# A change to a kernel

A Trainium2 kernel in raw Bass. Each change is traced through the code before it is run; then its result is given, and at the end why.

## The inputs

The reference program's inputs, by name, type and shape:

~~~text
L0_attn_x: float32 [8, 512, 128]
L0_attn_Wq: float32 [128, 128]
L0_attn_bq: float32 [128]
L0_attn_Wk: float32 [128, 128]
L0_attn_bk: float32 [128]
L0_attn_Wv: float32 [128, 128]
L0_attn_bv: float32 [128]
L0_attn_temperature: float32 [16, 1, 1]
L0_ffn_wqkv: float32 [2, 128, 1536]
L0_ffn_q_scale: float32 [2, 64]
L0_ffn_k_scale: float32 [2, 64]
L0_ffn_wo: float32 [2, 512, 128]
L0_ffn_ln_g: float32 [2, 128]
L0_ffn_ln_b: float32 [2, 128]
L0_ffn_w1: float32 [2, 128, 682]
L0_ffn_b1: float32 [2, 682]
L0_ffn_w2: float32 [2, 341, 128]
L0_ffn_b2: float32 [2, 128]
L0_c: float32 [8, 128]
L0_wmod: float32 [128, 768]
~~~

## The kernel

This version passes the check below. Parts that the changes do not touch are left out, as marked.

~~~python
from contextlib import ExitStack
import numpy as np
import concourse.bass as bass
from concourse import mybir
F32 = mybir.dt.float32
F32R = mybir.dt.float32r
BF16 = mybir.dt.bfloat16
ALU = mybir.AluOpType
ACT = mybir.ActivationFunctionType
AX = mybir.AxisListType
P = 128
B, T, D = 8, 512, 128
J = T // P
HA, DA = 16, 8
HQ = 4
L = 2
H, DH, W = 8, 64, 64
INNER = H * DH
PAIRS = H // 2
NW = T // W
# ... lines 21 to 26 left out
EXP_LN = "natural_log_exp_and_others"
# ... lines 28 to 30 left out
NG = len(GROUPS)
STEPS = 2 * NG
# ... lines 33 to 41 left out
STREAMS = 2
B_BANKS = 4
AT_UNITS = [(p, g) for p in range(PAIRS) for g in range(2)]
NU = len(AT_UNITS)
PT_LAG, AV_LAG = 2, 3
# ... lines 47 to 49 left out
def bank_uses():
    out = [("x2T",)]
    for l in range(L):
# ... lines 53 to 56 left out
        for n in range(NU + AV_LAG):
            for name, lag in (("sim", 0), ("pT", PT_LAG), ("av", AV_LAG)):
                if 0 <= n - lag < NU:
                    out.append((name, l, n - lag))
        out += [("wo", l), ("tok", l), ("lnT", l)]
        out += [(name, l, c) for name in ("gate", "up") for c in range(3)] + [("w2", l)]
    return out + [("yT",)]
# ... lines 64 to 95 stand in the diff
            return stack.enter_context(nc.sbuf_tensor(name, shape, dt))
        def sb(name, shape, dt=F32):
            return tensor_in(ctx, name, shape, dt)
        def sem(name):
            return ctx.enter_context(nc.semaphore(name))
        def sems(name, n=STREAMS):
            return [sem(f"{name}{s}") for s in range(n)]
        wqkv1_sb = sb("wqkv1_sb", [D, 3, D])
        wq_sb, wk_sb, wv_sb = (wqkv1_sb[:, n, :] for n in range(3))
        wqkv_sb = sb("wqkv_sb", [D, L, 3 * INNER])
# ... lines 106 to 117 left out
        rot = sb("rot", [P, L, J, 2, 2, DH])
        gate_bc = sb("gate_bc", [P, 2, B, D])
        mod_col = sb("mod_col", [D, B, 4])
        cT = sb("cT", [D, 2, B])
        ident = sb("ident", [P, P])
# ... lines 123 to 129 stand in the diff
            stats, mv = sa("stats", [P, J, 6]), sa("mv", [P, J, 2])
# ... lines 131 to 137 stand in the diff
            rz = sa("rz", [P, E_RING, HQ])
            E = sa("E", [P, E_RING, HQ, T])
            kf = sa("kf", [P, 2, J, D])
# ... lines 141 to 146 left out
        def each(name, shape, dt=F32):
            return [sb(f"{name}{s}", shape, dt) for s in range(STREAMS)]
# ... lines 149 to 153 left out
        hs = each("hs", [D, T])
# ... lines 155 to 159 left out
        qk = [w[:, :].rearrange("p (i w n) -> p i w n", i=J, w=2) for w in work]
        v_al = each("v_al", [P, J, INNER])
        v_sh = [w[:, J * INNER:].rearrange("p (i n) -> p i n", i=J) for w in work]
        oT = [w[:, 0:PAIRS * T].rearrange("p (c t) -> p c t", c=PAIRS) for w in work]
        hn = [w[:, 0:T].rearrange("p (i n) -> p i n", i=J) for w in work]
        h2T = [w[:, T:2 * T] for w in work]
        gel = [[w[:, n * T:(n + 1) * T] for n in (2, 3, 0)] for w in work]
# ... lines 167 to 172 stand in the diff
        slots = []
        banks = []
        with ExitStack() as p_ctx:
            for n in range(SLOTS):
                slots.append(p_ctx.enter_context(nc.psum_tensor(f"slot{n}", [P, 2, 512], F32)))
            PREP_BANK = p_ctx.enter_context(nc.psum_tensor("prep_bank", [P, 512], F32))
            O_BANK = p_ctx.enter_context(nc.psum_tensor("o_bank", [P, 512], F32))
        for n in range(STREAMS * B_BANKS):
            banks.append(ctx.enter_context(nc.psum_tensor(f"bank{n}", [P, 512], F32)))
        k_scr = nc.dram_tensor("k_scr", (HQ, HQ, 4, DA, T), F32)
        v_scr = nc.dram_tensor("v_scr", (HQ, HQ, 4, DA, T), F32)
# ... lines 184 to 187 left out
        s_gates, s_gated = sem("s_gates"), sem("s_gated")
        s_chain = sem("s_chain")
        s_qbd = sem("s_qbd")
        x_first, x_loaded = sem("x_first"), sem("x_loaded")
        a_full, a_free = sems("a_full", SLOTS), sems("a_free", SLOTS)
        p_full, p_free = sem("p_full"), sem("p_free")
        ln_chain, split_chain = sem("ln_chain"), sem("split_chain")
        a_var, a_log, a_rstd = sem("a_var"), sem("a_log"), sem("a_rstd")
# ... lines 196 to 202 stand in the diff
        o_read = sem("o_read")
        x2_ready = sem("x2_ready")
        b_full = [sems(f"b_full{s}_", B_BANKS) for s in range(STREAMS)]
        b_free = [sems(f"b_free{s}_", B_BANKS) for s in range(STREAMS)]
        b_chain = sems("b_chain")
        x2_var, x2_log, x2_rstd = sems("x2_var"), sems("x2_log"), sems("x2_rstd")
        b_var, b_log, b_rstd = sems("b_var"), sems("b_log"), sems("b_rstd")
# ... lines 210 to 220 stand in the diff
        max2 = sems("max2")
        rz2_ready = sems("rz2_ready")
        pr_ready = sems("pr_ready")
# ... lines 224 to 230 stand in the diff
            passed(pe, a_free[n % SLOTS], b * SLOT_USES[n % SLOTS] + n // SLOTS)
            return slots[n % SLOTS], a_full[n % SLOTS]
# ... lines 233 to 256 left out
        def b_see(eng, s, k, step):
            m, n = b_at(step)
            eng.wait_ge(b_full[s][m], k * B_PER[m] + n + 1)
            return banks[B_BANKS * s + m], b_free[s][m]
# ... lines 261 to 283 left out
        def _(sp):
            def load(dst, src, s=s_w):
                sp.dma_start(dst, src).then_inc(s, 16)
# ... lines 287 to 304 stand in the diff
                sp.dma_start(v_sh[s][0:W, 1:J, :], v_al[s][W:P, 0:J - 1, :]).then_inc(v_shifted[s], 16)
# ... lines 306 to 316 stand in the diff
            load(rows[:], rows_in_.partition_broadcast(P), s_first)
            load(wqkv1_sb[:], wqkv1, s_first)
            for b in range(1, B):
# ... lines 320 to 325 stand in the diff
            load(w1_sb[:], w1)
            load(w2_sb[:], w2)
            sp.wait_ge(s_mask_done, 1)
            load(mask[W:P], mask[0:W], s_mask_both)
            a_parts(1, 1)
            for i in range((B - 2) // 2):
# ... lines 332 to 345 stand in the diff
        def _(pool):
            pool.memset(ident[:], 0.0).then_inc(s_ident, 1)
# ... lines 348 to 351 left out
            pool.tensor_copy(ident_h[:], ident[:]).then_inc(s_ident, 1)
            pool.memset(mask[0:W], 0.0).then_inc(s_mask, 1)
            pool.wait_ge(s_mask, 1)
            pool.affine_select(out=mask[0:W], in_=mask[0:W], compare_op=ALU.is_ge, fill=MASKED, base=0,
                               pattern=[[0, 5], [1, 2 * W]], channel_multiplier=-1).then_inc(s_mask, 1)
            pool.wait_ge(s_mask, 2)
            pool.affine_select(out=mask[0:W], in_=mask[0:W], compare_op=ALU.is_ge, fill=MASKED, base=W,
# ... lines 359 to 366 stand in the diff
                if g == 0:
                    pool.wait_ge(q_copied, b + 1)
                if j >= QZ_SLOTS:
                    passed(pool, av_done, b * NG + g - QZ_SLOTS + 1)
                pool.tensor_tensor(qz[:, hh, j % QZ_SLOTS, :, DA * hh:DA * hh + DA],
                                   qT[:, par, j, :].rearrange("p (q h d) -> p q h d", q=HQ, h=HQ)[:, :, hh, :],
                                   rz[:, g % E_RING, :].unsqueeze(2).broadcast_to([P, HQ, DA]),
# ... lines 374 to 408 stand in the diff
            a_batch(0, 0)
            for i in range((B - 2) // 2):
                a_batch(2 * i + 1, 1)
# ... lines 412 to 425 stand in the diff
            act.wait_ge(s_c, 32)
            act.activation(cT[:, 0, :], c_col, ACT.Exp, scale=-1.0).then_inc(s_silexp, 1)
            def a_rsqrt(b):
# ... lines 429 to 431 left out
                act.activation(rstd0[:], logs[:], ACT.Exp, scale=-0.5).then_inc(a_rstd, 1)
            def a_modulate(b):
                stand(act)
                bank = p_see(act, b, "xT")
                act.activation(hT[:], bank[:].rearrange("p (j n) -> p j n", j=J), ACT.Identity,
                               scale=mod_col[:, b, 0:1], bias=mod_col[:, b, 1:2]).then_inc(p_free, 1)
# ... lines 438 to 453 left out
            def b_rsqrt(s, k, l):
                act.wait_ge(b_var[s], k * L + l + 1)
                act.activation(logs2[s][:], var2[s][:], ACT.Ln).then_inc(b_log[s], 1)
                act.wait_ge(b_log[s], k * L + l + 1)
                act.activation(rstd02[s][:], logs2[s][:], ACT.Exp, scale=-0.5).then_inc(b_rstd[s], 1)
            def b_enter_rsqrt(s, k):
                act.wait_ge(x2_var[s], k + 1)
                act.activation(logs1[s][:], var1[s][:], ACT.Ln).then_inc(x2_log[s], 1)
                act.wait_ge(x2_log[s], k + 1)
                act.activation(rstd1[s][:], logs1[s][:], ACT.Exp, scale=-0.5).then_inc(x2_rstd[s], 1)
            def b_enter(s, k):
                y_rows = y[s][:].rearrange("f (p j) -> f j p", j=J)
                stand(act)
                bank, free = b_see(act, s, k, ("x2T",))
                b = 2 * k + s
                act.activation(y_rows, bank[:].rearrange("p (j n) -> p j n", j=J), ACT.Identity,
                               scale=mod_col[:, b, 2:3], bias=mod_col[:, b, 3:4]).then_inc(free, 1)
            def b_shift(s, k, l, half):
                y_done(act, s, k, l, half)
                act.activation(hs[s][0:W, :], y[s][0:W, :], ACT.Copy).then_inc(hs_low[s], 1)
            def b_square(s, k, l, n):
                i, w = divmod(n, 2)
# ... lines 476 to 495 stand in the diff
            def b_exp(s, k, l, u):
                bank, free = b_see(act, s, k, ("sim", l, u))
                act.wait_ge(max2[s], (k * L + l) * NU + u + 1)
# ... lines 499 to 504 left out
            def b_probsT(s, k, l, u):
                bank, free = b_see(act, s, k, ("pT", l, u))
# ... lines 507 to 510 left out
                act.activation(prT[s][:, u % 2], bank[:].rearrange("p (w n) -> p w n", w=4),
                               ACT.Copy).then_inc(free, 1)
            def b_ln(s, k, l):
                bank, free = b_see(act, s, k, ("lnT", l))
                act.activation(h2T[s], bank[:], ACT.Identity, scale=lng_col[l], bias=lnb_col[l]).then_inc(free, 1)
# ... lines 516 to 548 stand in the diff
                    if prep:
# ... lines 550 to 560 left out
            for i in range((B - 2) // 2):
                a_batch(2 * i + 1, 1)
# ... lines 563 to 576 stand in the diff
                state = [0, 0]
# ... lines 578 to 586 left out
            s_start, s_link, _ = chained(s_chain, 0)
# ... lines 588 to 590 left out
            def b_link_of(s, k):
                def link(ins):
                    b_links[s] += 1
                    ins.then_inc(b_chain[s], 1)
                    dve.wait_ge(b_chain[s], k * B_CHAIN + b_links[s])
                return link
# ... lines 597 to 649 left out
            def newton(v, r, t, link):
                link(dve.scalar_tensor_tensor(t, v, -0.5, r, ALU.mult, ALU.mult))
                link(dve.tensor_tensor(t, t, r, ALU.mult))
                return dve.scalar_tensor_tensor(r, t, 1.5, r, ALU.add, ALU.mult)
# ... lines 654 to 700 left out
            def b_enter_var(s, k):
                var_of(x_sb[:, 2 * k + s], stats1[s], mv1[s], var1[s][:], b_link_of(s, k), x2_var[s])
            def b_enter_normalize(s, k):
                dve.wait_ge(x2_rstd[s], k + 1)
                link = b_link_of(s, k)
                link(newton(var1[s][:], rstd1[s][:], tmp1[s][:], link))
                normalize(xn2[s], x_sb[:, 2 * k + s], mv1[s], rstd1[s]).then_inc(xn2_ready[s], 1)
            def b_shift(s, k, l, half):
                y_done(dve, s, k, l, half)
# ... lines 710 to 725 stand in the diff
                                  .broadcast_to([P, H, 2, 32]), ALU.mult).then_inc(free, 1)
                dve.tensor_reduce(ss[s][:, i, w, :], sq[s][:, n % 2, :].rearrange("p (h d) -> p h d", h=H),
                                  AX.X, ALU.add).then_inc(ss_ready[s], 1)
# ... lines 729 to 743 stand in the diff
                dve.tensor_copy(q_bd[s][W:P, :, 2 * i:2 * i + 2, 1, :],
                                bank[:].rearrange("p (c w t) -> p c w t", c=PAIRS, w=2)[W:P]).then_inc(free, 1)
            def b_pad_v(s, k, l):
                b_see(dve, s, k, ("kT", l, J - 1))
                dve.memset(v_sh[s][0:W, 0, :], 0.0).then_inc(v_pad[s], 1)
            def b_max(s, k, l, u):
                bank, _ = b_see(dve, s, k, ("sim", l, u))
                dve.tensor_reduce(neg2[s][:, u, :], bank[:].rearrange("p (w n) -> p w n", w=4), AX.X, ALU.max,
                                  negate=True).then_inc(max2[s], 1)
            def b_sums(s, k, l, u):
                b_done(dve, s, k, ("sim", l, u))
                dve.reciprocal(rz2[s][:, u, :], z2[s][:, u, :]).then_inc(rz2_ready[s], 1)
            def b_heads_out(s, k, l, u):
                p, g = AT_UNITS[u]
                bank, free = b_see(dve, s, k, ("av", l, u))
                dve.tensor_copy(oT[s][:, p, 4 * W * g:4 * W * (g + 1)], bank[:, 0:4 * W]).then_inc(free, 1)
            def b_residual(s, k, l):
                bank, free = b_see(dve, s, k, ("wo", l))
                y_read(dve, s, k, l, 0)
                dve.tensor_tensor(y[s][:], bank[:], y[s][:], ALU.add).then_inc(free, 1)
            def b_ln_var(s, k, l):
                bank, _ = b_see(dve, s, k, ("tok", l))
                var_of(bank[:].rearrange("p (j f) -> p j f", j=J), stats2[s], mv2[s], var2[s][:],
                       b_link_of(s, k), b_var[s])
# ... lines 768 to 773 left out
            def b_up(s, k, l, c):
                bank, free = b_see(dve, s, k, ("up", l, c))
                b_done(dve, s, k, ("gate", l, c))
                dve.scalar_tensor_tensor(up[s][c][0:CH[c]], bank[0:CH[c]], b1_col[l][0][c],
                                         gel[s][c][0:CH[c]], ALU.add, ALU.mult).then_inc(free, 1)
            def b_down(s, k, l):
                bank, free = b_see(dve, s, k, ("w2", l))
                y_read(dve, s, k, l, 1)
                dve.scalar_tensor_tensor(y[s][:], bank[:], b2_col[l], y[s][:], ALU.add, ALU.add).then_inc(free, 1)
            def b_out(s, k):
                b = 2 * k + s
                bank, free = b_see(dve, s, k, ("yT",))
                dve.tensor_tensor(gated[s], bank[:].rearrange("p (j f) -> p j f", j=J),
                                  gate_bc[:, 1, b, :].unsqueeze(1).broadcast_to([P, J, D]),
                                  ALU.mult).then_inc(free, 1)
# ... lines 789 to 832 stand in the diff
                if n >= WEIGH_LAG + 1 and (n - WEIGH_LAG - 1) % 2 == 0:
# ... lines 834 to 863 left out
            a_step(B - 1, STEPS + 1)
            a_residual(B - 1)
            a_over(dve)
# ... lines 867 to 880 stand in the diff
            pe.wait_ge(s_sil, 1)
# ... lines 882 to 908 left out
            def a_scores(b, par, n):
# ... lines 910 to 921 stand in the diff
                pe.wait_ge(qz_ready, b * NG + g + 1)
                if g == 0:
                    passed(pe, o_read, b)
# ... lines 925 to 927 left out
                last.then_inc(av_done, 1)
# ... lines 929 to 949 left out
            def b_enter(s, k):
                pe.wait_ge(xn2_ready[s], k + 1)
                bank, full = b_take(pe, s, k, ("x2T",))
# ... lines 953 to 973 stand in the diff
                bank, full = b_take(pe, s, k, ("sim", l, u), *tiles)
                pe.matmul(bank[:], ident_h[:], mask[:, 2 * W * g:2 * W * (g + 4)],
# ... lines 976 to 981 left out
            def b_probsT(s, k, l, u):
                pe.wait_ge(pr_ready[s], (k * L + l) * NU + u + 1)
                bank, full = b_take(pe, s, k, ("pT", l, u))
# ... lines 985 to 1013 left out
            def b_ln_out(s, k, l):
                bank, full = b_take(pe, s, k, ("lnT", l), ("tok", l))
                for i in range(J):
                    last = pe.transpose(bank[:, P * i:P * (i + 1)], hn[s][:, i, :], ident[:])
                last.then_inc(full, 1)
            def b_hidden(s, k, l, c, a):
                bank, full = b_take(pe, s, k, (("up", "gate")[a], l, c), ("lnT", l))
                o = a * HID + P * c
                pe.matmul(bank[0:CH[c]], w1_sb[:, l, o:o + CH[c]], h2T[s], start=True, stop=True).then_inc(full, 1)
            def b_down(s, k, l):
                bank, full = b_take(pe, s, k, ("w2", l))
# ... lines 1025 to 1027 left out
                last.then_inc(full, 1)
            def b_leave(s, k):
                y_rows = y[s][:].rearrange("f (p j) -> f j p", j=J)
                bank, full = b_take(pe, s, k, ("yT",), ("w2", L - 1))
# ... lines 1032 to 1065 stand in the diff
            pe.wait_ge(s_first, 16 * 2)
            a_project_q(0)
# ... lines 1068 to 1077 left out
            a_batch(B - 1, 1, prep=False)
            for g in (NG - 2, NG - 1):
                a_values(B - 1, g)
# ... lines 1081 to 1095 stand in the diff
    cols[:, 0] = a["attn_bq"]
# ... lines 1097 to 1126 left out
    scale = base[None, :].astype(np.float32) ** power[:, None]
    scale = np.concatenate([scale, scale], -1).astype(np.float64)
# ... lines 1129 to 1134 left out
def kernel(**inputs):
# ... lines 1136 to 1139 left out
    for name, a in laid_out(inputs).items():
        a = np.ascontiguousarray(a)
        arrays[f"in_{name}"] = a
        args.append(nc.dram_tensor(f"in_{name}", a.shape, mybir.dt.from_np(a.dtype), kind="ExternalInput").ap())
# ... lines 1144 to 1147 left out
~~~

## The check

Each version is built for the chip and then run in the instruction-level simulator with its race detector on. The run must end, and the outputs must be finite and agree with the reference within bounds. A version can fail by a data race, a semaphore race, a deadlock, NaN or inf, wrong values, a read of memory that it has not written, or a refusal by the build. The simulator fills memory that was never written with NaN and refuses most reads of bytes that still belong to an earlier tile. The race detector takes semaphore waits and drains, with what follows from them, as order. Queue order serves between TensorE's matmuls and transposes, except in the row-tile case below; on another engine it does not order a compute instruction's write after an earlier compute instruction's read, whatever the distance. It also counts as data races, when nothing orders them, two engines on one PSUM bank and 32-partition quadrant, reads included; two matmuls from different row tiles of one tiling mode into one bank and quadrant; and two Pool instructions in which different Q7 cores both read or both write the same 16 partitions, the cores being counted from each operand's start partition. A wait on an engine's compute instruction covers its earlier compute instructions. Most reads of SBUF or PSUM bytes last written under another tensor's name are refused, padding included.

## Change 1, to the kernel above

~~~diff
--- before.py
+++ after.py
@@ -64,32 +64,19 @@
 B_USES = bank_uses()
 B_USE = {s: i for i, s in enumerate(B_USES)}
 B_PER = [len(range(k, len(B_USES), B_BANKS)) for k in range(B_BANKS)]
-def layer_steps():
-    out = [(("var",), 3.0), (("enter",), 4.0)]
-    for l in range(L):
-        out.append((("shift", l, 0), 1.5))
-        out += [(("rotate", l, n), 2.9) for n in range(2 * J)]
-        out.append((("norm", l), 2.0))
-        out += [(("scale", l, i), 1.5) for i in range(J)]
-        out += [(("heads", l, i), 1.7) for i in range(J)]
-        out.append((("pad", l), 0.3))
-        out += [(("attend", l, u), 2.9) for u in range(NU + AV_LAG)]
-        out += [(("wo", l), 2.5), (("shift", l, 1), 1.5), (("token", l), 3.0), (("ln", l), 3.0)]
-        out += [(("gate", l), 4.0), (("up", l), 3.0), (("down", l), 2.5)]
-    return out + [(("out",), 4.0)]
-def interleaved():
-    steps, at = [], 0.0
-    for step, length in layer_steps():
-        steps.append((at, step))
-        at += length
-    lag = at / (2 * L)
-    head = [step for t, step in steps if t < lag]
-    x = [(t - lag, 0, 0, step) for t, step in steps if t >= lag]
-    x_next = [(t + at - lag, 0, 1, step) for t, step in steps if t < lag]
-    y = [(t, 1, 0, step) for t, step in steps]
-    body = sorted(x + x_next + y, key=lambda e: e[0])
-    return head, [(s, ahead, step) for _, s, ahead, step in body]
-HEAD, BODY = interleaved()
+HEAD = {"PE": 0, "DVE": 0, "ACT": 0, "POOL": 0, "SP": 0}
+BODY = {n: "x" * g + "y" * g for n, g in {'PE': 110, 'DVE': 99, 'ACT': 86, 'POOL': 48, 'SP': 3}.items()}
+def merge(streams, order):
+    for c in order:
+        next(streams["xy".index(c)])
+def last_pass(engine):
+    left = BODY[engine].count("x") - HEAD[engine]
+    out = ""
+    for c in BODY[engine]:
+        if c == "y" or left > 0:
+            out += c
+            left -= c == "x"
+    return out
 def build(nc, x, wmod, wqkv1, wqkv, wo, w1, w2, cols_in, rows_in_, rotary, out):
     with ExitStack() as ctx:
         def tensor_in(stack, name, shape, dt=F32):
@@ -123,7 +110,6 @@
         ident_h = sb("ident_h", [P, P], BF16)
         mask = sb("mask", [P, 5 * 2 * W], BF16)
         x_sb = sb("x_sb", [P, B, J, D])
-        q_bd = [sb(f"q_bd{s}", [P, PAIRS, NW, 2, W]) for s in range(STREAMS)]
         with ExitStack() as a_ctx:
             def sa(name, shape, dt=F32):
                 return tensor_in(a_ctx, name, shape, dt)
@@ -131,7 +117,7 @@
             var_e, logs, rstd0, tmp4 = (sa(n, [P, J]) for n in ("var_e", "logs", "rstd0", "tmp4"))
             qT = sa("qT", [D, 2, J, P])
             hi, lo = sa("hi", [P, 2, J, D], F32R), sa("lo", [P, 2, J, D], F32R)
-            k_rows = sa("k_rows", [P, 2, HQ, T], F32R)
+            k_rows = sa("k_rows", [P, HQ, HQ, T], F32R)
             v_rows = sa("v_rows", [P, 2, HQ, T], F32R)
             neg_max = sa("neg_max", [P, STEPS, 2])
             z = sa("z", [P, STEPS, 2])
@@ -167,6 +153,7 @@
         up = [[w[:, (4 + n) * T:(5 + n) * T] for n in range(3)] for w in work]
         ss, rn, nt, nlog = (each(n, [P, J, 2, H]) for n in ("ss", "rn", "nt", "nlog"))
         kT = each("kT", [P, PAIRS, W + T])
+        q_bd = each("q_bd", [P, PAIRS, NW, 2, W])
         neg2, z2, rz2 = (each(n, [P, NU, 4]) for n in ("neg2_", "z2_", "rz2_"))
         prT = each("prT", [P, 2, 4, P])
         gated = [p[:, 0] for p in prT]
@@ -196,7 +183,9 @@
         xn_ready = sem("xn_ready")
         hT_ready = sem("hT_ready")
         q_copied = sem("q_copied")
-        parts_ready, parts_out, rows_in = sem("parts_ready"), sem("parts_out"), sem("rows_in")
+        parts_ready, parts_out = sem("parts_ready"), sem("parts_out")
+        v_in, k_in = sem("v_in"), sems("k_in", HQ)
+        k_zero = sem("k_zero")
         max_ready = sem("max_ready")
         rz_ready, qz_ready = sem("rz_ready"), sem("qz_ready")
         av_done = sem("av_done")
@@ -210,11 +199,10 @@
         xn2_ready = sems("xn2_ready")
         hs_low, hs_up = sems("hs_low"), sems("hs_up")
         sq_ready = sems("sq_ready")
-        k_copied, k_cos = sems("k_copied"), sems("k_cos")
         rot_sum = sems("rot_sum")
         ss_ready = sems("ss_ready")
         ss_all, ss_log, ss_rsqrt, rn_ready = sems("ss_all"), sems("ss_log"), sems("ss_rsqrt"), sems("rn_ready")
-        q_ready, k_ready = sems("q_ready"), sems("k_ready")
+        qk_ready = sems("qk_ready")
         q_low = sems("q_low")
         v_pad = sems("v_pad")
         v_shifted = sems("v_shifted")
@@ -224,7 +212,7 @@
         out_ready = sems("out_ready")
         stored = sems("stored")
         credited = (a_free + b_free[0] + b_free[1] + rot_sum + ss_ready + stored
-                    + [p_free, parts_out, rows_in, av_done, o_read])
+                    + [p_free, parts_out, v_in, av_done, o_read] + k_in)
         def passed(eng, s, n):
             eng.wait_ge(s, n + 1)
         def a_take(pe, b, n):
@@ -287,18 +275,22 @@
             def a_load(b, s):
                 sp.dma_start(x_sb[:, b], x[b].rearrange("(p j) f -> p j f", j=J)).then_inc(s, 16)
             def a_parts(b, par):
-                if isinstance(b, int) and b == 0:
-                    sp.wait_ge(parts_ready, 1)
-                passed(sp, rows_in, b * 16 * 2)
+                passed(sp, v_in, b * 16)
+                for hh in range(HQ):
+                    passed(sp, k_in[hh], b * 16)
                 for n, (scr, parts) in enumerate(((k_scr, (hi, hi, lo, lo)), (v_scr, (hi, lo, hi, lo)))):
                     sp.wait_ge(parts_ready, b * 2 + n + 1)
                     for t, part in enumerate(parts):
                         sp.dma_start(scr[:, :, t].rearrange("q h d s -> (q h) d s"),
                                      part[:, n].rearrange("p j f -> p (j f)").bitcast(F32)).then_inc(parts_out, 16)
                 passed(sp, parts_out, b * 16 * 8 + 16 * 8)
-                for scr, dst in ((k_scr, k_rows), (v_scr, v_rows)):
-                    sp.dma_start(dst[:, par].bitcast(F32),
-                                 scr[:].rearrange("q h t d s -> (h t d) q s")).then_inc(rows_in, 16)
+                sp.dma_start(v_rows[:, par].bitcast(F32),
+                             v_scr[:].rearrange("q h t d s -> (h t d) q s")).then_inc(v_in, 16)
+                for hh in range(HQ):
+                    if not (isinstance(b, int) and b == 0):
+                        sp.wait_ge(max_ready, b * STEPS - STEPS + (hh + 1) * (STEPS // HQ))
+                    sp.dma_start(k_rows[32 * hh:32 * hh + 32, hh].bitcast(F32),
+                                 k_scr[:, hh].rearrange("q t d s -> (t d) q s")).then_inc(k_in[hh], 16)
             def b_shift_v(s, k, l):
                 b_done(sp, s, k, ("kT", l, J - 1))
                 sp.dma_start(v_sh[s][W:P, :, :], v_al[s][0:W, :, :]).then_inc(v_shifted[s], 16)
@@ -306,11 +298,15 @@
             def b_store(s, k):
                 sp.wait_ge(out_ready[s], k + 1)
                 sp.dma_start(out[2 * k + s].rearrange("(p j) f -> p j f", j=J), gated[s]).then_inc(stored[s], 16)
-            def b_step(s, k, name, *at):
-                if name == "pad":
-                    b_shift_v(s, k, *at)
-                if name == "out":
-                    b_store(s, k)
+            now = [0] * STREAMS
+            def b_stream(s):
+                while True:
+                    for l in range(L):
+                        b_shift_v(s, now[s], l)
+                        yield
+                    b_store(s, now[s])
+                    now[s] = now[s] + 1
+                    yield
             load(cols[:], cols_in, s_c)
             load(wmod_sb, wmod, s_c)
             a_load(0, x_first)
@@ -320,6 +316,7 @@
                 a_load(b, x_loaded)
             for l in range(L):
                 load(rot[:, l], rotary, s_rot)
+            sp.wait_ge(k_zero, 1)
             a_parts(0, 0)
             load(wqkv_sb[:], wqkv)
             load(wo_sb[:], wo)
@@ -332,14 +329,13 @@
                 a_parts(2 * i + 2, 0)
                 a_parts(2 * i + 3, 1)
             a_over(sp)
-            for step in HEAD:
-                b_step(0, 0, *step)
+            streams = [b_stream(s) for s in range(STREAMS)]
+            merge(streams, "x" * HEAD["SP"])
             for k in range(B // STREAMS - 1):
-                for s, ahead, step in BODY:
-                    b_step(s, k + ahead if ahead else k, *step)
-            for s, ahead, step in BODY:
-                if not ahead:
-                    b_step(s, B // STREAMS - 1, *step)
+                now[:] = [k, k]
+                merge(streams, BODY["SP"])
+            now[:] = [B // STREAMS - 1] * STREAMS
+            merge(streams, last_pass("SP"))
             for s in range(STREAMS):
                 passed(sp, stored[s], 16 * (B // STREAMS))
         @block.gpsimd
@@ -359,8 +355,7 @@
                                pattern=[[0, 5], [-1, 2 * W]], channel_multiplier=1).then_inc(s_mask, 1)
             pool.wait_ge(s_mask, 3)
             pool.memset(mask[0:W, 0:W], MASKED).then_inc(s_mask_done, 1)
-            for s in range(STREAMS):
-                pool.memset(q_bd[s][:], 0.0).then_inc(s_qbd, 1)
+            pool.memset(k_rows[:].bitcast(F32), 0.0).then_inc(k_zero, 1)
             def a_weigh(b, par, g):
                 hh, j = GROUPS[g]
                 pool.wait_ge(rz_ready, b * NG + g + 1)
@@ -374,35 +369,37 @@
                                    ALU.mult).then_inc(qz_ready, 1)
             def b_rotary(s, k, l, n):
                 i, w = divmod(n, 2)
-                if w:
-                    done = (k * L + l) * J + i + 1
-                    pool.wait_ge(k_copied[s], done)
-                    v = qk[s][:, i, 1].rearrange("p (h d) -> p h d", h=H)
-                    pool.tensor_tensor(v, v, rot[:, l, i, 1, 0, :].unsqueeze(1).broadcast_to([P, H, DH]),
-                                       ALU.mult).then_inc(k_cos[s], 1)
-                    pool.wait_ge(k_cos[s], done)
                 b_done(pool, s, k, ("qk"[w], l, i))
                 pool.tensor_tensor(qk[s][:, i, w, :], qk[s][:, i, w, :], sinp[s][:, n % 2, :],
                                    ALU.add).then_inc(rot_sum[s], 1)
-            def b_scale_k(s, k, l, i):
-                if i == 0:
+            def b_scale(s, k, l, n):
+                i, w = divmod(n, 2)
+                if n == 0:
                     pool.wait_ge(rn_ready[s], k * L + l + 1)
                     passed(pool, rot_sum[s], (k * L + l + 1) * 2 * J)
-                v = qk[s][:, i, 1].rearrange("p (h d) -> p h d", h=H)
-                pool.tensor_tensor(v, v, rn[s][:, i, 1, :].unsqueeze(2).broadcast_to([P, H, DH]),
-                                   ALU.mult).then_inc(k_ready[s], 1)
+                v = qk[s][:, i, w].rearrange("p (h d) -> p h d", h=H)
+                pool.tensor_tensor(v, v, rn[s][:, i, w, :].unsqueeze(2).broadcast_to([P, H, DH]),
+                                   ALU.mult).then_inc(qk_ready[s], 1)
             def b_probs(s, k, l, u):
                 pool.wait_ge(rz2_ready[s], (k * L + l) * NU + u + 1)
                 pool.tensor_tensor(pr[s][:, u % PR_SLOTS], pr[s][:, u % PR_SLOTS],
                                    rz2[s][:, u, :].unsqueeze(2).broadcast_to([P, 4, 2 * W]),
                                    ALU.mult).then_inc(pr_ready[s], 1)
-            def b_step(s, k, name, *at):
-                if name == "rotate":
-                    b_rotary(s, k, *at)
-                if name == "scale":
-                    b_scale_k(s, k, *at)
-                if name == "attend" and at[1] < NU:
-                    b_probs(s, k, *at)
+            now = [0] * STREAMS
+            def b_stream(s):
+                while True:
+                    for l in range(L):
+                        for n in range(2 * J):
+                            b_rotary(s, now[s], l, n)
+                            yield
+                        for n in range(2 * J):
+                            b_scale(s, now[s], l, n)
+                            yield
+                        for u in range(NU):
+                            b_probs(s, now[s], l, u)
+                            if (l, u) == (L - 1, NU - 1):
+                                now[s] = now[s] + 1
+                            yield
             def a_batch(b, par):
                 for g in range(NG):
                     a_weigh(b, par, g)
@@ -412,14 +409,15 @@
                 a_batch(2 * i + 2, 0)
             a_batch(B - 1, 1)
             a_over(pool)
-            for step in HEAD:
-                b_step(0, 0, *step)
+            for s in range(STREAMS):
+                pool.memset(q_bd[s][:], 0.0).then_inc(s_qbd, 1)
+            streams = [b_stream(s) for s in range(STREAMS)]
+            merge(streams, "x" * HEAD["POOL"])
             for k in range(B // STREAMS - 1):
-                for s, ahead, step in BODY:
-                    b_step(s, k + ahead if ahead else k, *step)
-            for s, ahead, step in BODY:
-                if not ahead:
-                    b_step(s, B // STREAMS - 1, *step)
+                now[:] = [k, k]
+                merge(streams, BODY["POOL"])
+            now[:] = [B // STREAMS - 1] * STREAMS
+            merge(streams, last_pass("POOL"))
         @block.scalar
         def _(act):
             act.preload_act_table_set(EXP_LN)
@@ -476,20 +474,22 @@
                 bank, _ = b_see(act, s, k, ("qk"[w], l, i))
                 passed(act, ss_ready[s], (k * L + l) * 2 * J + max(n - 1, 0))
                 act.activation(sq[s][:, n % 2], bank[:], ACT.Square).then_inc(sq_ready[s], 1)
-                if w:
-                    act.activation(qk[s][:, i, 1, :], bank[:], ACT.Copy).then_inc(k_copied[s], 1)
-                    bank, free = b_see(act, s, k, ("v", l, i))
-                    act.activation(v_al[s][:, i, :], bank[:], ACT.Copy).then_inc(free, 1)
+            def b_values(s, k, l, i):
+                bank, free = b_see(act, s, k, ("v", l, i))
+                act.activation(v_al[s][:, i, :], bank[:], ACT.Copy).then_inc(free, 1)
             def b_norm(s, k, l):
                 act.wait_ge(ss_all[s], k * L + l + 1)
                 act.activation(nlog[s][:], ss[s][:], ACT.Ln).then_inc(ss_log[s], 1)
                 act.wait_ge(ss_log[s], k * L + l + 1)
                 act.activation(rn[s][:], nlog[s][:], ACT.Exp, scale=-0.5).then_inc(ss_rsqrt[s], 1)
             def b_heads(s, k, l, i):
+                if i == 0:
+                    act.wait_ge(s_qbd, s + 1)
                 bank, _ = b_see(act, s, k, ("qT", l, i))
                 act.activation(q_bd[s][0:W, :, 2 * i:2 * i + 2, 0, :],
                                bank[:].rearrange("p (c w t) -> p c w t", c=PAIRS, w=2)[0:W],
                                ACT.Copy).then_inc(q_low[s], 1)
+            def b_keys(s, k, l, i):
                 bank, free = b_see(act, s, k, ("kT", l, i))
                 act.activation(kT[s][:, :, W + P * i:W + P * i + P], bank[:].rearrange("p (c t) -> p c t", c=PAIRS),
                                ACT.Copy).then_inc(free, 1)
@@ -516,33 +516,48 @@
             def b_gelu(s, k, l, c):
                 bank, free = b_see(act, s, k, ("gate", l, c))
                 act.activation(gel[s][c][0:CH[c]], bank[0:CH[c]], ACT.Gelu, bias=b1_col[l][1][c]).then_inc(free, 1)
-            def b_step(s, k, name, *at):
-                if name == "var":
-                    b_enter_rsqrt(s, k)
-                if name == "enter":
-                    b_enter(s, k)
-                if name == "shift":
-                    b_shift(s, k, *at)
-                if name == "rotate":
-                    b_square(s, k, *at)
-                if name == "norm":
-                    b_norm(s, k, *at)
-                if name == "heads":
-                    b_heads(s, k, *at)
-                if name == "attend":
-                    l, u = at
-                    if u < NU:
-                        b_exp(s, k, l, u)
-                    if PT_LAG <= u < NU + PT_LAG:
-                        b_probsT(s, k, l, u - PT_LAG)
-                if name == "token":
-                    b_rsqrt(s, k, *at)
-                if name == "ln":
-                    b_ln(s, k, *at)
-                if name == "gate":
-                    for c in range(3):
-                        b_gelu(s, k, *at, c)
-                    act.preload_act_table_set(EXP_LN)
+            now = [0] * STREAMS
+            def b_stream(s):
+                while True:
+                    b_enter_rsqrt(s, now[s])
+                    yield
+                    b_enter(s, now[s])
+                    yield
+                    for l in range(L):
+                        b_shift(s, now[s], l, 0)
+                        yield
+                        for n in range(2 * J):
+                            b_square(s, now[s], l, n)
+                            yield
+                            if n % 2:
+                                b_values(s, now[s], l, n // 2)
+                                yield
+                        b_norm(s, now[s], l)
+                        yield
+                        for i in range(J):
+                            b_heads(s, now[s], l, i)
+                            yield
+                            b_keys(s, now[s], l, i)
+                            yield
+                        for u in range(NU + PT_LAG):
+                            if u < NU:
+                                b_exp(s, now[s], l, u)
+                                yield
+                            if u >= PT_LAG:
+                                b_probsT(s, now[s], l, u - PT_LAG)
+                                yield
+                        b_shift(s, now[s], l, 1)
+                        yield
+                        b_rsqrt(s, now[s], l)
+                        yield
+                        b_ln(s, now[s], l)
+                        yield
+                        for c in range(3):
+                            b_gelu(s, now[s], l, c)
+                        act.preload_act_table_set(EXP_LN)
+                        if l == L - 1:
+                            now[s] = now[s] + 1
+                        yield
             def a_batch(b, par, prep=True):
                 for n in range(STEPS):
                     a_exp(b, n)
@@ -563,14 +578,13 @@
                 a_batch(2 * i + 2, 0)
             a_batch(B - 1, 1, False)
             a_over(act)
-            for step in HEAD:
-                b_step(0, 0, *step)
+            streams = [b_stream(s) for s in range(STREAMS)]
+            merge(streams, "x" * HEAD["ACT"])
             for k in range(B // STREAMS - 1):
-                for s, ahead, step in BODY:
-                    b_step(s, k + ahead if ahead else k, *step)
-            for s, ahead, step in BODY:
-                if not ahead:
-                    b_step(s, B // STREAMS - 1, *step)
+                now[:] = [k, k]
+                merge(streams, BODY["ACT"])
+            now[:] = [B // STREAMS - 1] * STREAMS
+            merge(streams, last_pass("ACT"))
         @block.vector
         def _(dve):
             def chained(s, per):
@@ -710,16 +724,12 @@
                 dve.tensor_copy(hs[s][W:P, 1:T], y[s][W:P, 0:T - 1]).then_inc(hs_up[s], 1)
             def b_rotate(s, k, l, n):
                 i, w = divmod(n, 2)
-                if w:
-                    dve.wait_ge(k_copied[s], (k * L + l) * J + i + 1)
-                    bank, free = b_see(dve, s, k, ("k", l, i))
-                else:
-                    dve.wait_ge(sq_ready[s], (k * L + l) * 2 * J + n + 1)
-                    bank, free = b_see(dve, s, k, ("q", l, i))
-                    dve.tensor_tensor(qk[s][:, i, 0, :].rearrange("p (h d) -> p h d", h=H),
-                                      bank[:].rearrange("p (h d) -> p h d", h=H),
-                                      rot[:, l, i, 0, 0, :].unsqueeze(1).broadcast_to([P, H, DH]), ALU.mult)
+                bank, free = b_see(dve, s, k, ("qk"[w], l, i))
+                dve.tensor_tensor(qk[s][:, i, w, :].rearrange("p (h d) -> p h d", h=H),
+                                  bank[:].rearrange("p (h d) -> p h d", h=H),
+                                  rot[:, l, i, w, 0, :].unsqueeze(1).broadcast_to([P, H, DH]), ALU.mult)
                 passed(dve, rot_sum[s], (k * L + l) * 2 * J + max(n - 1, 0))
+                dve.wait_ge(sq_ready[s], (k * L + l) * 2 * J + n + 1)
                 dve.tensor_tensor(sinp[s][:, n % 2, :].rearrange("p (h a r) -> p h a r", h=H, a=2),
                                   bank[:].rearrange("p (h a r) -> p h a r", h=H, a=2)[:, :, ::-1, :],
                                   rot[:, l, i, w, 1, :].rearrange("p (a r) -> p a r", a=2).unsqueeze(1)
@@ -729,15 +739,9 @@
             def b_norm(s, k, l):
                 passed(dve, ss_ready[s], (k * L + l + 1) * 2 * J)
                 dve.tensor_scalar(ss[s][:], ss[s][:], NORM_MIN2, SHIFT2, ALU.max, ALU.mult).then_inc(ss_all[s], 1)
-            def b_scale(s, k, l, i):
-                if i == 0:
-                    dve.wait_ge(ss_rsqrt[s], k * L + l + 1)
-                    newton(ss[s][:], rn[s][:], nt[s][:], b_link_of(s, k)).then_inc(rn_ready[s], 1)
-                    dve.wait_ge(rn_ready[s], k * L + l + 1)
-                passed(dve, rot_sum[s], (k * L + l) * 2 * J + 2 * i + 1)
-                v = qk[s][:, i, 0].rearrange("p (h d) -> p h d", h=H)
-                dve.tensor_tensor(v, v, rn[s][:, i, 0, :].unsqueeze(2).broadcast_to([P, H, DH]),
-                                  ALU.mult).then_inc(q_ready[s], 1)
+            def b_rnorm(s, k, l):
+                dve.wait_ge(ss_rsqrt[s], k * L + l + 1)
+                newton(ss[s][:], rn[s][:], nt[s][:], b_link_of(s, k)).then_inc(rn_ready[s], 1)
             def b_heads(s, k, l, i):
                 bank, free = b_see(dve, s, k, ("qT", l, i))
                 dve.wait_ge(q_low[s], (k * L + l) * J + i + 1)
@@ -789,44 +793,54 @@
                 b_done(dve, s, k, ("yT",))
                 dve.tensor_tensor(gated[s], gated[s], x_sb[:, b], ALU.add).then_inc(out_ready[s], 1)
                 b_link_end(s)
-            def b_step(s, k, name, *at):
-                if name == "var":
-                    b_enter_var(s, k)
-                if name == "enter":
-                    b_enter_normalize(s, k)
-                if name == "shift":
-                    b_shift(s, k, *at)
-                if name == "rotate":
-                    b_rotate(s, k, *at)
-                if name == "norm":
-                    b_norm(s, k, *at)
-                if name == "scale":
-                    b_scale(s, k, *at)
-                if name == "heads":
-                    b_heads(s, k, *at)
-                if name == "pad":
-                    b_pad_v(s, k, *at)
-                if name == "attend":
-                    l, u = at
-                    if u < NU:
-                        b_max(s, k, l, u)
-                    if 1 <= u <= NU:
-                        b_sums(s, k, l, u - 1)
-                    if u >= AV_LAG:
-                        b_heads_out(s, k, l, u - AV_LAG)
-                if name == "wo":
-                    b_residual(s, k, *at)
-                if name == "token":
-                    b_ln_var(s, k, *at)
-                if name == "ln":
-                    b_ln(s, k, *at)
-                if name == "up":
-                    for c in range(3):
-                        b_up(s, k, *at, c)
-                if name == "down":
-                    b_down(s, k, *at)
-                if name == "out":
-                    b_out(s, k)
+            now = [0] * STREAMS
+            def b_stream(s):
+                while True:
+                    b_enter_var(s, now[s])
+                    yield
+                    b_enter_normalize(s, now[s])
+                    yield
+                    for l in range(L):
+                        b_shift(s, now[s], l, 0)
+                        yield
+                        for n in range(2 * J):
+                            b_rotate(s, now[s], l, n)
+                            yield
+                        b_norm(s, now[s], l)
+                        yield
+                        b_rnorm(s, now[s], l)
+                        yield
+                        for i in range(J):
+                            b_heads(s, now[s], l, i)
+                            yield
+                        b_pad_v(s, now[s], l)
+                        yield
+                        for u in range(NU + AV_LAG):
+                            if u < NU:
+                                b_max(s, now[s], l, u)
+                                yield
+                            if 1 <= u <= NU:
+                                b_sums(s, now[s], l, u - 1)
+                                yield
+                            if u >= AV_LAG:
+                                b_heads_out(s, now[s], l, u - AV_LAG)
+                                yield
+                        b_residual(s, now[s], l)
+                        yield
+                        b_shift(s, now[s], l, 1)
+                        yield
+                        b_ln_var(s, now[s], l)
+                        yield
+                        b_ln(s, now[s], l)
+                        yield
+                        for c in range(3):
+                            b_up(s, now[s], l, c)
+                            yield
+                        b_down(s, now[s], l)
+                        yield
+                    b_out(s, now[s])
+                    now[s] = now[s] + 1
+                    yield
             def a_step(b, n):
                 if n < STEPS:
                     a_max(b, n)
@@ -867,14 +881,13 @@
             for s in range(STREAMS):
                 s_link(dve.memset(kT[s][:, :, 0:W], 0.0))
                 s_link(dve.memset(hs[s][W:P, 0:1], 0.0))
-            for step in HEAD:
-                b_step(0, 0, *step)
+            streams = [b_stream(s) for s in range(STREAMS)]
+            merge(streams, "x" * HEAD["DVE"])
             for k in range(B // STREAMS - 1):
-                for s, ahead, step in BODY:
-                    b_step(s, k + ahead if ahead else k, *step)
-            for s, ahead, step in BODY:
-                if not ahead:
-                    b_step(s, B // STREAMS - 1, *step)
+                now[:] = [k, k]
+                merge(streams, BODY["DVE"])
+            now[:] = [B // STREAMS - 1] * STREAMS
+            merge(streams, last_pass("DVE"))
         @block.tensor
         def _(pe):
             pe.wait_ge(s_c, 32)
@@ -910,12 +923,14 @@
                 g, half = divmod(n, 2)
                 hh, j = GROUPS[g]
                 if n == 0:
-                    passed(pe, rows_in, (b + 1) * 16 * 2)
+                    passed(pe, v_in, (b + 1) * 16)
+                if n % (STEPS // HQ) == 0:
+                    passed(pe, k_in[hh], (b + 1) * 16)
                 slot, full = a_take(pe, b, n)
                 for m in range(2):
                     q = 2 * half + m
-                    last = pe.matmul(slot[:, m], k_rows[32 * hh:32 * hh + 32, par, q, P * j:P * (j + 1)],
-                                     v_rows[32 * hh:32 * hh + 32, par, q, :], start=True, stop=True)
+                    last = pe.matmul(slot[:, m], k_rows[:, hh, q, P * j:P * (j + 1)], v_rows[:, par, q, :],
+                                     start=True, stop=True)
                 last.then_inc(full, 1)
             def a_values(b, g):
                 hh, j = GROUPS[g]
@@ -953,21 +968,18 @@
                 for j in range(J):
                     last = pe.transpose(bank[:, P * j:P * (j + 1)], xn2[s][:, j, :], ident[:])
                 last.then_inc(full, 1)
-            def b_project(s, k, l, n):
-                i, w = divmod(n, 2)
-                if n == 0:
+            def b_project(s, k, l, i, c):
+                if i == c == 0:
                     hs_wait(s, k, l, 0)
-                for c in ((0,), (1, 2))[w]:
-                    bank, full = b_take(pe, s, k, ("qkv"[c], l, i))
-                    pe.matmul(bank[:], hs[s][:, P * i:P * (i + 1)], wqkv_sb[:, l, INNER * c:INNER * (c + 1)],
-                              start=True, stop=True).then_inc(full, 1)
-            def b_heads(s, k, l, i):
-                for w in range(2):
-                    pe.wait_ge((q_ready, k_ready)[w][s], (k * L + l) * J + i + 1)
-                    bank, full = b_take(pe, s, k, (("qT", "kT")[w], l, i))
-                    for p in range(PAIRS):
-                        last = pe.transpose(bank[:, P * p:P * (p + 1)], qk[s][:, i, w, P * p:P * (p + 1)], ident[:])
-                    last.then_inc(full, 1)
+                bank, full = b_take(pe, s, k, ("qkv"[c], l, i))
+                pe.matmul(bank[:], hs[s][:, P * i:P * (i + 1)], wqkv_sb[:, l, INNER * c:INNER * (c + 1)],
+                          start=True, stop=True).then_inc(full, 1)
+            def b_heads(s, k, l, i, w):
+                pe.wait_ge(qk_ready[s], (k * L + l) * 2 * J + 2 * i + w + 1)
+                bank, full = b_take(pe, s, k, (("qT", "kT")[w], l, i))
+                for p in range(PAIRS):
+                    last = pe.transpose(bank[:, P * p:P * (p + 1)], qk[s][:, i, w, P * p:P * (p + 1)], ident[:])
+                last.then_inc(full, 1)
             def b_scores(s, k, l, u):
                 p, g = AT_UNITS[u]
                 tiles = [(t, l, 2 * g + i) for t in ("qT", "kT") for i in range(2)] if u < 2 else []
@@ -1032,34 +1044,45 @@
                 for j in range(J):
                     last = pe.transpose(bank[:, P * j:P * (j + 1)], y_rows[:, j, :], ident[:])
                 last.then_inc(full, 1)
-            def b_step(s, k, name, *at):
-                if name == "enter":
-                    b_enter(s, k)
-                if name == "rotate":
-                    b_project(s, k, *at)
-                if name == "heads":
-                    b_heads(s, k, *at)
-                if name == "attend":
-                    l, u = at
-                    if u < NU:
-                        b_scores(s, k, l, u)
-                    if PT_LAG <= u < NU + PT_LAG:
-                        b_probsT(s, k, l, u - PT_LAG)
-                    if u >= AV_LAG:
-                        b_values(s, k, l, u - AV_LAG)
-                if name == "wo":
-                    b_project_out(s, k, *at)
-                if name == "token":
-                    b_ln_in(s, k, *at)
-                if name == "ln":
-                    b_ln_out(s, k, *at)
-                if name in ("gate", "up"):
-                    for c in range(3):
-                        b_hidden(s, k, *at, c, int(name == "gate"))
-                if name == "down":
-                    b_down(s, k, *at)
-                if name == "out":
-                    b_leave(s, k)
+            now = [0] * STREAMS
+            def b_stream(s):
+                while True:
+                    b_enter(s, now[s])
+                    yield
+                    for l in range(L):
+                        for i in range(J):
+                            for c in range(3):
+                                b_project(s, now[s], l, i, c)
+                                yield
+                        for i in range(J):
+                            for w in range(2):
+                                b_heads(s, now[s], l, i, w)
+                                yield
+                        for u in range(NU + AV_LAG):
+                            if u < NU:
+                                b_scores(s, now[s], l, u)
+                                yield
+                            if PT_LAG <= u < NU + PT_LAG:
+                                b_probsT(s, now[s], l, u - PT_LAG)
+                                yield
+                            if u >= AV_LAG:
+                                b_values(s, now[s], l, u - AV_LAG)
+                                yield
+                        b_project_out(s, now[s], l)
+                        yield
+                        b_ln_in(s, now[s], l)
+                        yield
+                        b_ln_out(s, now[s], l)
+                        yield
+                        for a in (1, 0):
+                            for c in range(3):
+                                b_hidden(s, now[s], l, c, a)
+                                yield
+                        b_down(s, now[s], l)
+                        yield
+                    b_leave(s, now[s])
+                    now[s] = now[s] + 1
+                    yield
             pe.wait_ge(s_ident, 2)
             a_transpose(0)
             pe.wait_ge(s_setup, 1)
@@ -1081,15 +1104,13 @@
             a_over(pe)
             pe.wait_ge(s_w, 16 * N_W)
             pe.wait_ge(s_mask_both, 16)
-            pe.wait_ge(s_qbd, STREAMS)
-            for step in HEAD:
-                b_step(0, 0, *step)
+            streams = [b_stream(s) for s in range(STREAMS)]
+            merge(streams, "x" * HEAD["PE"])
             for k in range(B // STREAMS - 1):
-                for s, ahead, step in BODY:
-                    b_step(s, k + ahead if ahead else k, *step)
-            for s, ahead, step in BODY:
-                if not ahead:
-                    b_step(s, B // STREAMS - 1, *step)
+                now[:] = [k, k]
+                merge(streams, BODY["PE"])
+            now[:] = [B // STREAMS - 1] * STREAMS
+            merge(streams, last_pass("PE"))
 def laid_out(inputs):
     a = {n[3:]: np.asarray(v) for n, v in inputs.items()}
     cols = np.zeros((P, N_COLS), np.float32)
~~~

### Trace

1. Hunks in order.
- `HEAD`/`BODY` become per-engine counts, with `merge` and `last_pass`.
- `q_bd` moves from before `a_ctx` to `each(...)` after it.
- `k_rows` goes from `[P, 2, HQ, T]` to `[P, HQ, HQ, T]`.
- `rows_in` is split into `v_in`, four `k_in`, and `k_zero`. `k_copied`, `k_cos`, `q_ready` and `k_ready` go; `qk_ready` comes; `credited` is updated.
- SP: `a_parts` loads K per head behind `max_ready`; streams become generators.
- Pool: `k_rows` memset, `q_bd` memset after `a_over`, `b_rotary` without the cosine multiply, `b_scale` for q and k.
- ACT: `b_square` loses its copy, `b_values` and `b_keys` are split out, and `b_heads` waits on `s_qbd`.
- DVE: `b_rotate` is rewritten, and `b_scale` becomes `b_rnorm`.
- PE: scores contract over 128 rows, project and heads are split, and the `s_qbd` wait goes.

2. Do the step counts match the generators?
- PE: 2 + 2·(12 + 8 + 24 + 3 + 6 + 1) = 110.
- DVE: 3 + 2·(1 + 8 + 1 + 1 + 4 + 1 + 24 + 4 + 3 + 1) = 99.
- ACT: 2 + 2·(1 + 12 + 1 + 8 + 16 + 4) = 86.
- Pool: 2·(8 + 8 + 8) = 48. SP: 2 + 1 = 3.
All equal `BODY`. With `HEAD` zero, pass k runs all x, then all y. `now[s]` rises at each pass end and is reset to the same value by `now[:] = [k, k]`. For pass 0, 1 and 3, indices are 0, 1, 3. `last_pass` keeps all g of each letter. The counts close.

3. Does PE bank order still follow `bank_uses`? Projects go q, k, v per i as before, heads go qT, kT per i, and attention goes sim, pT, av per u. `for a in (1, 0)` gives gate c0..2, then up c0..2. The printed part matches; lines 53 to 56 are left out, but the PE issue order there equals the former one. All engines take x before y, so no cross-stream cycle appears.

4. Space: `k_rows` grows from 16 KiB to 4·4·512·4 = 32 KiB per partition. `q_bd` is 4·8·2·64·4 = 16 KiB per stream, 32 KiB in all, and leaves the A-phase footprint. A shrinks by 16 KiB net; B keeps its total.

5. Who writes the K bytes? `pool.memset(k_rows[:].bitcast(F32), 0.0).then_inc(k_zero, 1)` writes all rows. SP waits `k_zero` before `a_parts(0, 0)`, then loads rows 32hh..32hh+31 of block hh. PE waits `v_in` and `k_in[hh]`, both following that wait. Off-head rows are zero, and `v_rows` is fully loaded with finite data, so the 128-row contraction adds zeros. The operands are [128, 128] and [128, 512], with one bank of output each. The values are right.

6. Can the single-buffered K be overwritten early? For b = 1, hh = 0, SP waits `max_ready` at 32 - 32 + 8 = 8; for hh = 3, at 32. For b = 7, hh = 0, it is 200. The slot strategy `if j >= QZ_SLOTS ... g - QZ_SLOTS` implies head-major groups, four per head, eight steps per head. A maximum of step 7 follows the matmul of step 7, given one increment per step (`a_max` is left out). Those waits depend only on batch b-1, whose K is already loaded, so no cycle forms. `passed(sp, k_in[hh], b * 16)` precedes the scratch rewrite, so the earlier scratch reads have ended.

7. Is the moved `q_bd` zeroed in time? Pool memsets both after `a_over(pool)`. ACT waits `s_qbd` at s + 1 before its first write. DVE writes after `q_low`, and PE reads after both. The body of `a_over` is left out; it guards every other B tensor sharing that memory. The removed PE wait is carried through ACT.

8. Pool rotary and scale: `b_done` for q or k waits for the release made by DVE's sine multiply, which covers the cosine multiply into `qk`. `b_scale` waits `rn_ready` and `rot_sum` for all 8 sums at n = 0. `qk_ready` reaches 2i + w + 1 before the transposes: 1 for the first, 8 for the last of layer 0. Ordered.

9. Now the q and k projection banks. ACT `b_square` does `b_see`, `passed(act, ss_ready[s], ... max(n - 1, 0))`, then `act.activation(sq..., bank[:], ACT.Square).then_inc(sq_ready[s], 1)`. DVE `b_rotate` does `b_see`, then at once `dve.tensor_tensor(qk..., bank[:]..., rot...)`. Only after that come `passed(dve, rot_sum...)` and `dve.wait_ge(sq_ready[s], ... + n + 1)`. Does anything order the Square and the cosine multiply?

10. Trip n = 0, s = 0, k = 0, l = 0. ACT waits the bank's `b_full`, and `ss_ready` at 0 + 1, met by the credit. DVE waits the same `b_full`. Both then read the same bank over all 128 partitions. The `sq_ready` wait at 1 comes after the cosine read, so it orders only the sine read. In the other direction, the Square waits on nothing that this cosine multiply signals.

11. Trip n = 3: ACT's wait is `ss_ready` at 3, meaning the reduce of n = 2's predecessor set, 0 and 1, is done; DVE can be in step 3's cosine while ACT squares bank k of i = 1. Trip n = 7 has `ss_ready` at 7, reduces 0 to 5, again not step 7. Formerly q waited `sq_ready` before its cosine, and k waited `k_copied`, issued behind the Square on ACT, before touching the bank. Both waits are gone from in front of the first read.

12. The Trainium skill's page on PSUM says that ScalarE and VectorE accesses to one bank and quadrant at once raise `PSUM_COLLISION`, reads against reads included. The check counts such an unordered pair as a data race.

13. Remaining places: the qT bank is ordered by `q_low` between ACT's lower half and DVE's upper half. `sinp` reuse follows `rot_sum`, and `sq` reuse follows `ss_ready`.

14. Forecast: the A-phase changes hold in the printed lines, the generators count correctly, and no cycle was found. The fault met first is the unordered pair of ACT Square and DVE cosine multiply on each q and k bank, present from the first rotate step on every schedule. The values themselves would be right, so the race detector should be what rejects it.

Verdict before the run: it fails with a data race (chance of passing: 4 in 100).

### Result

The version failed with a data race.

~~~text
PsumBankConflict: PSUM bank conflict (core 0): Activation READ(bank1) and the earlier DVE READ(bank1) both use PSUM bank 1, partitions 0-31, and nothing orders them: the earlier instruction is DVE instruction #636 and engine Activation is only synchronized with DVE instructions through #635.
Prior Instruction I-6209 : DVE TensorTensor wait:S[b_full0_1]>=1 out=[dt.float32@work0_set:[[4096, 128], [1, 512]]] in=[dt.float32@bank1_set:[[512, 128], [1, 512]], dt.float32@rot_set:[[2048, 128], [0, 8], [1, 64]]] op=AluOpType.mult 
Current Instruction I-2614 : ACT Activation wait:S[ss_ready0]>=1 out=[dt.float32@rot_work0_set:[[2048, 128], [1, 512]]] in=[dt.float32@bank1_set:[[512, 128], [1, 512]], 0, 1, 0] func=ActivationFunctionType.Square  update:S[sq_ready0]++1
~~~

## Trying a fix

Steps 9 to 11 found it: I-6209 is the cosine multiply reading `bank1` after only `b_full0_1`; I-2614 is the Square. Activation is synchronized with DVE through #635, while the cosine is #636. A repair needs `sq_ready` awaited before the first read, for q and k alike.

~~~diff
--- before.py
+++ after.py
@@ -726,9 +726,9 @@
                 i, w = divmod(n, 2)
                 bank, free = b_see(dve, s, k, ("qk"[w], l, i))
+                dve.wait_ge(sq_ready[s], (k * L + l) * 2 * J + n + 1)
                 dve.tensor_tensor(qk[s][:, i, w, :].rearrange("p (h d) -> p h d", h=H),
                                   bank[:].rearrange("p (h d) -> p h d", h=H),
                                   rot[:, l, i, w, 0, :].unsqueeze(1).broadcast_to([P, H, DH]), ALU.mult)
                 passed(dve, rot_sum[s], (k * L + l) * 2 * J + max(n - 1, 0))
-                dve.wait_ge(sq_ready[s], (k * L + l) * 2 * J + n + 1)
                 dve.tensor_tensor(sinp[s][:, n % 2, :].rearrange("p (h a r) -> p h a r", h=H, a=2),
                                   bank[:].rearrange("p (h a r) -> p h a r", h=H, a=2)[:, :, ::-1, :],
~~~

Each Square now ends before either DVE read of its bank. The Square of step n waits only for reduces through n - 2, so the earlier wait closes no cycle, and its count is unchanged. The release still follows the sine multiply. What remains is a second fault hidden behind the first, most likely at the single-buffered `k_rows`, the moved `q_bd` or a left-out wait; the printed lines show none. Chance of passing: 80 in 100.

The patched version passed the check.

The run confirms that waiting for `sq_ready` before the cosine multiply clears the rejection, and that no second fault shows in the simulator; the patched version was not run on a chip. The patch cures the fault for q and k alike. It gives up the overlap of that multiply with the Square on one bank, which was the fault, and keeps the rest of the change. Its hunks were not tested one by one.

Two sentences of the try go too far. The rule asks only for an order between the Square and the two DVE reads, so waiting for `sq_ready` first is one repair and not the only one. The Square also waits for `b_full` and, at a layer's first step, for all earlier reduces; the move still adds no cycle, because the cosine multiply and the `rot_sum` wait that it passes signal nothing.

## Why change 1 failed

Two engines may not use one PSUM bank and quadrant at once, two reads included; a shared start signal such as `b_full` lets both begin. The rule comes from the check and from the Trainium skill's page "PSUM — Partial Sum Buffer". Before the change, q waited on `sq_ready`, and k on `k_copied`, whose ACT copy came after the Square. On a chip, overlapping reads can give error status 1004 and mostly wrong data for colliding readers.

The trace in hindsight. The forecast was right about the fault, and steps 9 to 11 decided it.

Step 14 goes too far in "The values themselves would be right", which can hold for the simulator at most: the Trainium skill's PSUM page reports mostly wrong data for colliding readers, so correct values are not assured on a chip.

Step 1 is wrong in counting `k_zero` among the parts of `rows_in`: it is a new semaphore for Pool's memset.

Step 6 guessed the head-major order and one `max_ready` increment per step; step 7 rested on `a_over`, step 8 on `b_done`, whose body is left out too, and step 3 on the unprinted bank order. The patched version passes with those parts unchanged, which settles these doubts for the simulator only.

To carry over. When a rewrite merges branches, or moves or drops a wait, around accesses to a PSUM bank that another engine also uses, check that some wait still orders the two engines' accesses to the same bank and quadrant, because two reads by ScalarE and VectorE collide as well.
